# A change to a kernel

A Trainium2 kernel in raw Bass. Each change is traced through the code before it is run; then its result is given, and at the end why.

## The inputs

The reference program's inputs, by name, type and shape:

~~~text
x: float32 [4, 256, 256]
ctx_512: float32 [4, 256, 64]
g_xattn: float32 [1]
g_ffn: float32 [1]
L0_xattn_W0: float32 [8, 64, 32]
L0_xattn_a_self0: float32 [8, 32]
L0_xattn_a_neigh0: float32 [8, 32]
L0_xattn_b0: float32 [8, 32]
L0_xattn_W1: float32 [8, 256, 32]
L0_xattn_a_self1: float32 [8, 32]
L0_xattn_a_neigh1: float32 [8, 32]
L0_xattn_b1: float32 [8, 32]
L0_ffn_Wg1: float32 [8, 256]
L0_ffn_Wg2: float32 [8, 8]
L0_ffn_Wup: float32 [8, 128, 256]
L0_ffn_bup: float32 [8, 128]
L0_ffn_Wdown: float32 [8, 256, 128]
L0_ffn_bdown: float32 [8, 256]
~~~

## The kernel

This version passes the check below. Parts that the changes do not touch are left out, as marked.

~~~python
from contextlib import ExitStack
import numpy as np
import concourse.bass as bass
from concourse import mybir
ALU = mybir.AluOpType
ACT = mybir.ActivationFunctionType
AX = mybir.AxisListType
F32 = mybir.dt.float32
F32R = mybir.dt.float32r
BF16 = mybir.dt.bfloat16
I32 = mybir.dt.int32
U32 = mybir.dt.uint32
P = 128
B, N, D = 4, 256, 256
FIN = 64
H, FO = 8, 32
E, HE = 8, 128
T = B * N
NT = T // P
C = N // P
STEPS = B * E
PICK_LAG = 8
DOWN_LAG = PICK_LAG + 2
SILU_SLOTS = PICK_LAG + 1
HID_SLOTS = 3
WQ = 4
EQ = E // WQ
WARM_UP = 16
EPS = 1e-5
MASK = 1e10
LRELU = 0.2
PK_W0, PK_B0, PK_GATE, PK_BUP, PK_WG1, PK_WG2 = 0, 256, 258, 260, 268, 284
PK = PK_WG2 + E * E
def build(nc, x, ctx_in, ctx_t, small, w1, bias_2, b0_r, b1_r, wup, wdown, bdown_2, check_w, avec, out):
    with ExitStack() as stack:
        def sb(name, shape, dt=F32):
            return stack.enter_context(nc.sbuf_tensor(name, shape, dt))
        def sem(name):
            return stack.enter_context(nc.semaphore(name))
# ... lines 40 to 47 left out
        gates = sb("gates", [P, 2])
        w1_sb = sb("w1_sb", [P, C, H * FO])
        bias_sb = sb("bias_sb", [64, 2, H * FO])
        wup_sb = sb("wup_sb", [P, C, E * HE])
# ... lines 52 to 55 left out
        w0_hi, w0_lo = sb("w0_hi", [P, H * FO], F32R), sb("w0_lo", [P, H * FO], F32R)
        w1_hi, w1_lo = sb("w1_hi", [P, C, H * FO], F32R), sb("w1_lo", [P, C, H * FO], F32R)
        wup_hi, wup_lo = sb("wup_hi", [P, C, E * HE], F32R), sb("wup_lo", [P, C, E * HE], F32R)
        wdown_hi, wdown_lo = sb("wdown_hi", [P, E, D], F32R), sb("wdown_lo", [P, E, D], F32R)
# ... lines 60 to 74 left out
        twice = sb("twice", [P, B, N], F32R)
        elu_exp = sb("elu_exp", [P, B, C, N])
        h1 = sb("h1", [P, B, C, N])
        h1_hi, h1_lo = sb("h1_hi", [P, B, C, N], F32R), sb("h1_lo", [P, B, C, N], F32R)
# ... lines 79 to 97 left out
        xt_hi, xt_lo = sb("xt_hi", [P, B, C, N], F32R), sb("xt_lo", [P, B, C, N], F32R)
# ... lines 99 to 101 left out
        logits = sb("logits", [P, NT, E])
        ltop = sb("ltop", [P, NT, 8])
        lidx = sb("lidx", [P, NT, 8], U32)
        lidx_f = sb("lidx_f", [P, NT, 8])
        ldiff = sb("ldiff", [P, NT])
        lth = sb("lth", [P, NT])
        prob = sb("prob", [P, 2, NT])
        hit = sb("hit", [P, 2, NT, E])
        score = sb("score", [P, NT, E])
        score_hi = sb("score_hi", [P, NT, E], F32R)
        score_parts = sb("score_parts", [P, NT, 2 * E])
        score_t = sb("score_t", [2 * E, B, N], F32R)
        act_out = sb("act_out", [P, SILU_SLOTS, N])
        hid = sb("hid", [P, 2, N])
        hid_hi, hid_lo = sb("hid_hi", [P, HID_SLOTS, N], F32R), sb("hid_lo", [P, HID_SLOTS, N], F32R)
        out_sb = sb("out_sb", [P, NT, D])
        pick_f = out_sb[0:2 * E, 0:E * P // D, :].rearrange("k a (b n) -> k (a b) n", n=P)
        def slots(t):
            flat = t.rearrange("p b c n -> p (b c n)") if len(t.shape) == 4 else t.rearrange("p a b -> p (a b)")
            return [flat[:, k * C * N:(k + 1) * C * N].rearrange("p (c n) -> p c n", c=C) for k in range(4)]
        gz, gexp, pr, alpha_t = slots(elu_exp[:])
        sc, sc2, alpha, gh = slots(h1[:])
        feat, fprod, gh_t, spare_slot = slots(out_sb[:])
        mask, a01_bc, a23_bc, b_bc = slots(xn[:])
        gneg = fprod
# ... lines 127 to 137 left out
        bank = stack.enter_context(nc.psum_tensor("bank", [P, 8, 512], F32))
        TURN, ONCE, TWICE, FEAT0, FEAT1 = (2, 0, 2, 0), 4, 5, (6, 7, 6, 7), (1, 3, 6, 7)
        XT, ROUTE, UP, PICK, DOWN = 0, 2, (4, 5), (1, 3), (6, 7)
        x_in = [sem(f"x_in{b}") for b in range(B)]
        ctx_ld, small_ld, w1_ld, bias_ld, wup_ld, wdown_ld, bdown_ld, check_ld = (
            sem(n) for n in ("ctx_ld", "small_ld", "w1_ld", "bias_ld", "wup_ld", "wdown_ld", "bdown_ld", "check_ld"))
        raw_zero, ident_bf_rdy, ident_rdy, pick_raw, pick_rdy, consts_rdy, ones_r_rdy, gates_rdy, bias_zero = (
            sem(n) for n in ("raw_zero", "ident_bf_rdy", "ident_rdy", "pick_raw", "pick_rdy", "consts_rdy", "ones_r_rdy",
                             "gates_rdy", "bias_zero"))
        ctx_hi_rdy, ctx_lo_rdy, w0_hi_rdy, w0_lo_rdy, w1_hi_rdy, w1_lo_rdy, wup_hi_rdy, wup_lo_rdy = (
            sem(n) for n in ("ctx_hi_rdy", "ctx_lo_rdy", "w0_hi_rdy", "w0_lo_rdy", "w1_hi_rdy", "w1_lo_rdy", "wup_hi_rdy",
                             "wup_lo_rdy"))
        wdown_hi_rdy, wdown_lo_rdy, bdown_hi_rdy, bdown_lo_rdy, wg1_hi_rdy, wg1_lo_rdy, bias_hi_rdy, bias_rdy = (
# ... lines 151 to 155 left out
        feat0_mm, neg0_rdy, exp0_rdy, h1_rdy, h1_hi_rdy, h1_lo_rdy = (
            sem(n) for n in ("feat0_mm", "neg0_rdy", "exp0_rdy", "h1_rdy", "h1_hi_rdy", "h1_lo_rdy"))
        feat1_mm, neg1_rdy, exp1_rdy, elu1_rdy, xa_rdy = (
            sem(n) for n in ("feat1_mm", "neg1_rdy", "exp1_rdy", "elu1_rdy", "xa_rdy"))
        peaks_part, peaks_rdy, peaks_all_rdy, check_step, xsq_rdy, flag_step, good_rdy, flag_rdy = (
            sem(n) for n in ("peaks_part", "peaks_rdy", "peaks_all_rdy", "check_step", "xsq_rdy", "flag_step", "good_rdy",
                             "flag_rdy"))
        stat_rdy, mv_rdy, veps_rdy, rstd_rdy, xn_rdy, xt_mm, xt_hi_rdy, xt_lo_rdy = (
            sem(n) for n in ("stat_rdy", "mv_rdy", "veps_rdy", "rstd_rdy", "xn_rdy", "xt_mm", "xt_hi_rdy", "xt_lo_rdy"))
        gate_mm, gate_in_rdy, gate_h_rdy, logit_step, ldiff_rdy, lidx_rdy, lth_rdy, score_step, score_rdy, score_mm, score_t_rdy = (
            sem(n) for n in ("gate_mm", "gate_in_rdy", "gate_h_rdy", "logit_step", "ldiff_rdy", "lidx_rdy", "lth_rdy",
# ... lines 167 to 172 left out
                             "g_row_mm", "g_max", "g_exp"))
        g_alpha, g_alpha_mm, g_alpha_t, g_out_mm, g_z, g_neg, g_zexp, g_h, g_h_mm, g_h_t, g_xa = (
            sem(n) for n in ("g_alpha", "g_alpha_mm", "g_alpha_t", "g_out_mm", "g_z", "g_neg", "g_zexp", "g_h", "g_h_mm",
                             "g_h_t", "g_xa"))
        block = stack.enter_context(nc.Block())
        VEC_HEAD = 5
        VEC_LAYER = 4 + H * VEC_HEAD
        VEC_GRAPH = 6 + 2 * VEC_LAYER
        LOGIT_STEPS = 2 + C
        SCORE_STEPS = 9
        def pair(b):
            return slice(C * b, C * b + C)
        def turned_bank(b):
            return bank[:, TURN[b], 0:N].bitcast(BF16).rearrange("p (c n) -> p c n", c=C)
        def both(k):
            return bank[:, k, :].rearrange("p (c n) -> p c n", c=C)
        def quarter(q):
            return slice(q * EQ * HE, (q + 1) * EQ * HE), slice(q * EQ, (q + 1) * EQ)
        def on_general(eng, body):
            eng.wait_ge(flag_rdy, 1)
            v = eng.value_load(flag[0:1, 0:1])
            with eng.If(v != 0):
                body()
            with eng.Else():
                eng.wait_ge(flag_rdy, 1)
            eng.wait_ge(flag_rdy, 1)
        @block.sync
        def _(sp):
            def load_x(b):
                sp.dma_start(x_sb[:, pair(b), :], x[b].rearrange("(c p) d -> p c d", p=P)).then_inc(x_in[b], 16)
            load_x(0)
            load_x(1)
            sp.dma_start(small_sb[:], small).then_inc(small_ld, 16)
            sp.wait_ge(bias_zero, 1)
            sp.dma_start(bias_sb[0:33:32, :, :], bias_2).then_inc(bias_ld, 16)
            load_x(2)
            load_x(3)
            sp.dma_start(w1_sb[:], w1).then_inc(w1_ld, 16)
            sp.dma_start(wup_sb[:], wup).then_inc(wup_ld, 16)
            sp.dma_start(wdown_sb[:], wdown).then_inc(wdown_ld, 16)
            sp.dma_start(bdown_sb[:], bdown_2).then_inc(bdown_ld, 16)
            sp.dma_start(check_sb[:], check_w).then_inc(check_ld, 16)
            sp.dma_start(a_sb[:], avec.rearrange("k h o -> h k o")).then_inc(check_ld, 16)
            def store(run):
                for b in range(B):
                    sp.wait_ge(out_rdy, NT * run + C * (b + 1))
                    sp.dma_start(out[b].rearrange("(c p) d -> p c d", p=P), out_sb[:, pair(b), :]).then_inc(stored, 16)
                sp.wait_ge(stored, 16 * B * (run + 1))
            store(0)
            def general():
                sp.dma_start(b_bc[:, 0, :], b0_r.broadcast_to([P, H * FO])).then_inc(g_bc_ld, 16)
                sp.dma_start(b_bc[:, 1, :], b1_r.broadcast_to([P, H * FO])).then_inc(g_bc_ld, 16)
                for k in range(4):
                    sp.dma_start(a_bc[k][:, 0, :], avec[k].rearrange("h o -> (h o)").rearrange("(a n) -> a n", a=1)
                                 .broadcast_to([P, H * FO])).then_inc(g_bc_ld, 16)
                with sp.Fori(0, B) as b:
                    sp.wait_ge(g_xa, b + 1)
                    sp.dma_start(ctxt_b, ctx_t[:, bass.ds(b * N, N)]).then_inc(g_graph_ld, 16)
                store(1)
            on_general(sp, general)
        def row_power(pool, run, b):
            nb = run * B + b
            pool.wait_ge(mv_rdy, (nb + 1) * C)
            nc.gpsimd.tensor_scalar(veps[:, pair(b)], mv[:, pair(b), 1], EPS, None, ALU.add).then_inc(veps_rdy, 1)
            pool.wait_ge(veps_rdy, nb + 1)
            nc.gpsimd.tensor_tensor(rstd[:, pair(b)], veps[:, pair(b)], powers[:, 0:C], ALU.pow).then_inc(rstd_rdy, 1)
        def scores(pool, run, b):
            nb = run * B + b
            r = pair(b)
            done = [nb * SCORE_STEPS]
            def link(ins, chained=True):
                done[0] += 1
                ins.then_inc(score_step, 1)
                if chained:
                    pool.wait_ge(score_step, done[0])
            pool.wait_ge(lidx_rdy, C * (nb + 1))
            link(nc.gpsimd.tensor_copy(lidx_f[:, r, 0:2], lidx[:, r, 0:2]))
            pool.wait_ge(lth_rdy, nb + 1)
            link(nc.gpsimd.tensor_scalar(prob[:, 0, r], lth[:, r], 0.5, 0.5, ALU.mult, ALU.add), False)
            link(nc.gpsimd.tensor_scalar(prob[:, 1, r], lth[:, r], -0.5, 0.5, ALU.mult, ALU.add))
            for k in range(2):
                for t in range(C * b, C * b + C):
                    link(nc.gpsimd.tensor_scalar(hit[:, k, t, :], expert_no[:], lidx_f[:, t, k:k + 1], prob[:, k, t:t + 1],
                                                 ALU.is_equal, ALU.mult), k == 1 and t == C * b + C - 1)
            link(nc.gpsimd.tensor_tensor(score[:, r, :], hit[:, 0, r, :], hit[:, 1, r, :], ALU.add))
            link(nc.gpsimd.tensor_copy(score_hi[:, r, :], score[:, r, :]))
            if run >= 1:
                pool.wait_ge(score_mm, run * B)
            nc.gpsimd.tensor_copy(score_parts[:, r, 0:E], score_hi[:, r, :].bitcast(F32)).then_inc(score_rdy, 1)
            nc.gpsimd.tensor_tensor(score_parts[:, r, E:2 * E], score[:, r, :], score_hi[:, r, :].bitcast(F32),
                                    ALU.subtract).then_inc(score_rdy, 1)
            assert done[0] == (nb + 1) * SCORE_STEPS
        @block.gpsimd
        def _(pool):
# ... lines 267 to 286 left out
            for t in range(C * (B - 1), NT):
                pool.wait_ge(top_rdy, t + 1)
                nc.gpsimd.tensor_scalar(onehot[:, t, :], x_sb[:, t, :], top[:, t, 0:1], None, ALU.is_equal).then_inc(onehot_rdy, 1)
            pool.wait_ge(w1_hi_rdy, 1)
            nc.gpsimd.tensor_tensor(w1_lo[:], w1_sb[:], w1_hi[:].bitcast(F32), ALU.subtract).then_inc(w1_lo_rdy, 1)
            def wup_part(q):
                cols, _ = quarter(q)
                pool.wait_ge(wup_hi_rdy, q + 1)
                nc.gpsimd.tensor_tensor(wup_lo[:, :, cols], wup_sb[:, :, cols], wup_hi[:, :, cols].bitcast(F32),
                                        ALU.subtract).then_inc(wup_lo_rdy, 1)
            def wdown_part(q):
                _, es = quarter(q)
                pool.wait_ge(wdown_hi_rdy, q + 1)
                nc.gpsimd.tensor_tensor(wdown_lo[:, es, :], wdown_sb[:, es, :], wdown_hi[:, es, :].bitcast(F32),
                                        ALU.subtract).then_inc(wdown_lo_rdy, 1)
            wup_part(0)
            row_power(pool, 0, 0)
            wup_part(1)
            wup_part(2)
            scores(pool, 0, 0)
            row_power(pool, 0, 1)
            wup_part(3)
            row_power(pool, 0, 2)
            row_power(pool, 0, 3)
            for q in range(WQ):
                wdown_part(q)
            scores(pool, 0, 1)
            done = [0]
            def link(ins):
                done[0] += 1
                ins.then_inc(check_step, 1)
                pool.wait_ge(check_step, done[0])
            def tt(o, a, b, op):
                link(nc.gpsimd.tensor_tensor(o, a, b, op))
            def ts(o, a, *rest):
                link(nc.gpsimd.tensor_scalar(o, a, *rest))
            def check_bound():
# ... lines 324 to 353 left out
            check_bound()
            scores(pool, 0, 2)
            check_rows()
            scores(pool, 0, 3)
            def general():
                for b in range(B):
                    row_power(pool, 1, b)
                for b in range(B):
                    scores(pool, 1, b)
            on_general(pool, general)
        def act_xt(act, run, b):
            act.wait_ge(xt_mm, run * B + b + 1)
            nc.scalar.copy(xt_hi[:, b, :, :], both(XT)).then_inc(xt_hi_rdy, 1)
        def act_gate(act, run, b):
            act.wait_ge(gate_in_rdy, run * B + b + 1)
            nc.scalar.activation(gate_h[:, pair(b), :], gate_in[:, pair(b), :], ACT.Tanh).then_inc(gate_h_rdy, 1)
        def act_diff(act, run, b):
            act.wait_ge(ldiff_rdy, run * B + b + 1)
            nc.scalar.activation(lth[:, pair(b)], ldiff[:, pair(b)], ACT.Tanh, scale=0.5).then_inc(lth_rdy, 1)
        def act_silu(act, run, k):
            n = run * STEPS + k
            act.wait_ge(up_mm, n + 1)
            if n >= SILU_SLOTS:
                act.wait_ge(hid_rdy, n - SILU_SLOTS + 1)
            nc.scalar.activation(act_out[:, n % SILU_SLOTS, :], bank[:, UP[n % 2], 0:N], ACT.Silu,
                                 bias=bup_sb[:, k % E:k % E + 1]).then_inc(silu_rdy, 1)
        def act_hid(act, run, k):
            n = run * STEPS + k
            act.wait_ge(hid_rdy, n + 1)
            if n >= HID_SLOTS:
                act.wait_ge(down_mm, n - HID_SLOTS + 1)
            nc.scalar.copy(hid_hi[:, n % HID_SLOTS, :], hid[:, n % 2, :]).then_inc(hid_hi_rdy, 1)
        def act_experts(act, run, extra):
            for i in range(STEPS + PICK_LAG):
                b, e = i // E, i % E
                if i < STEPS:
                    act_silu(act, run, i)
                    if b >= 1 and e == 1:
                        act_gate(act, run, b)
                    if e == 1 + min(b, 1):
                        act_diff(act, run, b)
                for step in extra.get(i, ()):
                    step()
                if i >= PICK_LAG:
                    act_hid(act, run, i - PICK_LAG)
                if e == 4 and b + 1 < B:
                    act_xt(act, run, b + 1)
                if run == 0 and 12 <= i < 12 + NT:
                    t = i - 12
                    nc.scalar.activation(out_sq(t), x_sb[:, t, :], ACT.Square, accum_out=xsq[:, t:t + 1]).then_inc(xsq_rdy, 1)
        def out_sq(t):
            return h1[:, t // 2, t % 2, :]
        @block.scalar
        def _(act):
            act.dma_start(ctx_sb[:], ctx_in).then_inc(ctx_ld, 16)
            nc.scalar.preload_act_table(ACT.Exp)
            act.wait_ge(ctx_ld, 16)
            nc.scalar.copy(ctx_parts[:, :, 0:FIN], ctx_sb[:]).then_inc(ctx_hi_rdy, 1)
            def turned(b):
                act.wait_ge(turn_mm, b + 1)
                nc.scalar.copy(onehot_t[:, b, :, :], turned_bank(b)).then_inc(onehot_t_rdy, 1)
            def once_copy(b):
                act.wait_ge(once_mm, b + 1)
                nc.scalar.copy(once[:, b, :, :], bank[:, ONCE, 0:N].rearrange("p (c n) -> p c n", c=C)).then_inc(once_rdy, 1)
            def twice_copy(b):
                act.wait_ge(twice_mm, b + 1)
                nc.scalar.copy(twice[:, b, :], bank[:, TWICE, 0:N]).then_inc(twice_rdy, 1)
            def minus0(b):
                act.wait_ge(feat0_mm, b + 1)
                nc.scalar.activation(elu_exp[:, b, :, :], both(FEAT0[b]), ACT.Relu, scale=-1.0).then_inc(neg0_rdy, 1)
            def exp0(b):
                act.wait_ge(neg0_rdy, b + 1)
                nc.scalar.activation(elu_exp[:, b, :, :], elu_exp[:, b, :, :], ACT.Exp, scale=-1.0).then_inc(exp0_rdy, 1)
            def h1_part(b):
                act.wait_ge(h1_rdy, b + 1)
                nc.scalar.copy(h1_hi[:, b, :, :], h1[:, b, :, :]).then_inc(h1_hi_rdy, 1)
            def minus1(b):
                act.wait_ge(feat1_mm, b + 1)
                nc.scalar.activation(elu_exp[:, b, :, :], both(FEAT1[b]), ACT.Relu, scale=-1.0).then_inc(neg1_rdy, 1)
            def exp1(b):
                act.wait_ge(neg1_rdy, b + 1)
                nc.scalar.activation(elu_exp[:, b, :, :], elu_exp[:, b, :, :], ACT.Exp, scale=-1.0).then_inc(exp1_rdy, 1)
            def wup_part(q):
                cols, _ = quarter(q)
                act.wait_ge(wup_ld, 16)
                nc.scalar.copy(wup_hi[:, :, cols], wup_sb[:, :, cols]).then_inc(wup_hi_rdy, 1)
            def wdown_part(q):
                _, es = quarter(q)
                act.wait_ge(wdown_ld, 16)
                nc.scalar.copy(wdown_hi[:, es, :], wdown_sb[:, es, :]).then_inc(wdown_hi_rdy, 1)
            turned(0)
            act.wait_ge(small_ld, 16)
            nc.scalar.copy(w0_hi[:], w0_sb).then_inc(w0_hi_rdy, 1)
            once_copy(0)
            act.wait_ge(bias_ld, 16)
            nc.scalar.copy(bias_parts[:], bias_sb[:]).then_inc(bias_hi_rdy, 1)
            turned(1)
            twice_copy(0)
            once_copy(1)
            turned(2)
            nc.scalar.activation(gates[:], small_sb[:, PK_GATE:PK_BUP], ACT.Tanh).then_inc(gates_rdy, 1)
            minus0(0)
            exp0(0)
            act.wait_ge(w1_ld, 16)
            nc.scalar.copy(w1_hi[:], w1_sb[:]).then_inc(w1_hi_rdy, 1)
            twice_copy(1)
            once_copy(2)
            turned(3)
            h1_part(0)
            twice_copy(2)
            minus0(1)
            exp0(1)
            once_copy(3)
            wup_part(0)
            h1_part(1)
            minus1(0)
            twice_copy(3)
            exp1(0)
            minus0(2)
            exp0(2)
            minus0(3)
            h1_part(2)
            exp0(3)
            minus1(1)
            exp1(1)
            wup_part(1)
            h1_part(3)
            minus1(2)
            act_xt(act, 0, 0)
            exp1(2)
            wup_part(2)
            minus1(3)
            exp1(3)
            act_gate(act, 0, 0)
            act_experts(act, 0, {1: [lambda: wup_part(3)], **{3 + 2 * q: [lambda q=q: wdown_part(q)] for q in range(WQ)}})
            def general():
                with act.Fori(0, B) as b:
                    act.wait_ge(g_vec, b * VEC_GRAPH + 1)
                    nc.scalar.activation(grstd[:], gve[:], ACT.Sqrt).then_inc(g_sqrt, 1)
                    for l in range(2):
                        act.wait_ge(g_feat_mm, b * 2 + (l + 1))
                        nc.scalar.copy(feat, bank[:, 0, :]).then_inc(g_feat, 1)
                        with act.Fori(0, H) as h:
                            turn = b * (2 * H) + h + (l * H + 1)
                            act.wait_ge(g_max, turn)
                            for c in range(C):
                                nc.scalar.activation(pr[:, c, :], sc2[:, c, :], ACT.Exp, bias=nmax[:, c:c + 1],
                                                     accum_out=psum_p[:, c:c + 1]).then_inc(g_exp, 1)
                            act.wait_ge(g_alpha_mm, turn)
                            nc.scalar.copy(alpha_t, bank[:, 2, :]).then_inc(g_alpha_t, 1)
                        act.wait_ge(g_z, b * 2 + (l + 1))
                        nc.scalar.activation(gneg, gz, ACT.Relu, scale=-1.0).then_inc(g_neg, 1)
                        act.wait_ge(g_neg, b * 2 + (l + 1))
                        nc.scalar.activation(gexp, gneg, ACT.Exp, scale=-1.0).then_inc(g_zexp, 1)
                        if l == 0:
                            act.wait_ge(g_h_mm, b + 1)
                            nc.scalar.copy(gh_t, bank[:, 4, :]).then_inc(g_h_t, 1)
                act_xt(act, 1, 0)
                act_gate(act, 1, 0)
                act_experts(act, 1, {})
            on_general(act, general)
        def pe_xt(pe, run, b):
            nb = run * B + b
            if nb == 0:
                pe.wait_ge(ident_rdy, 1)
            else:
                pe.wait_ge(xt_lo_rdy, nb)
            pe.wait_ge(xn_rdy, C * (nb + 1))
            for c in range(C):
                for t in range(C):
                    mm = nc.tensor.transpose(both(XT)[:, c, t * P:(t + 1) * P], xn[:, C * b + t, c * P:(c + 1) * P], ident[:])
            mm.then_inc(xt_mm, 1)
        def pe_gate(pe, run, b):
            nb = run * B + b
            if nb == 0:
                pe.wait_ge(wg1_lo_rdy, 1)
            else:
                pe.wait_ge(score_t_rdy, nb)
            pe.wait_ge(xt_lo_rdy, nb + 1)
            for t in range(C):
                dst = bank[:, ROUTE, t * 2 * E:(t + 1) * 2 * E]
                for c in range(C):
                    nc.tensor.matmul(dst, xt_hi[:, b, c, t * P:(t + 1) * P], wg1_parts[:, c, :], start=(c == 0), stop=False)
                    mm = nc.tensor.matmul(dst, xt_lo[:, b, c, t * P:(t + 1) * P], wg1_parts[:, c, :],
                                          start=False, stop=(c == C - 1))
            mm.then_inc(gate_mm, 1)
        def pe_score(pe, run, b):
            pe.wait_ge(score_rdy, 2 * (run * B + b + 1))
            for t in range(C):
                mm = nc.tensor.transpose(bank[0:2 * E, ROUTE, t * P:(t + 1) * P], score_parts[:, C * b + t, :], ident[:])
            mm.then_inc(score_mm, 1)
        def pe_up(pe, run, k):
            n = run * STEPS + k
            b, e = k // E, k % E
            cols = slice(e * HE, (e + 1) * HE)
            if n >= 2:
                pe.wait_ge(silu_rdy, n - 1)
            if n < E and n % EQ == 0:
                pe.wait_ge(wup_lo_rdy, n // EQ + 1)
            dst = bank[:, UP[n % 2], 0:N]
            for c in range(C):
                nc.tensor.matmul(dst, wup_hi[:, c, cols], xt_hi[:, b, c, :], start=(c == 0), stop=False)
                nc.tensor.matmul(dst, wup_lo[:, c, cols], xt_hi[:, b, c, :], start=False, stop=False)
                mm = nc.tensor.matmul(dst, wup_hi[:, c, cols], xt_lo[:, b, c, :], start=False, stop=(c == C - 1))
            mm.then_inc(up_mm, 1)
        def pe_pick(pe, run, k):
            n = run * STEPS + k
            b, e = k // E, k % E
            if e == 0:
                pe.wait_ge(score_t_rdy, run * B + b + 1)
            if n == 0:
                pe.wait_ge(pick_rdy, 1)
            if n == 1:
                pe.wait_ge(elu1_rdy, 2)
            if n >= 2:
                pe.wait_ge(hid_rdy, n - 1)
            nc.tensor.matmul(bank[:, PICK[n % 2], 0:N], pick[:, e, :], score_t[:, b, :], start=True, stop=True).then_inc(pick_mm, 1)
        def pe_down(pe, run, k):
            n = run * STEPS + k
            b, e = k // E, k % E
            nb = run * B + b
            if n == 0:
                pe.wait_ge(bdown_lo_rdy, 1)
            if n < E and n % EQ == 0:
                pe.wait_ge(wdown_lo_rdy, n // EQ + 1)
            if e == 0 and nb < 2:
                pe.wait_ge(elu1_rdy, 3 + nb)
            if e == 0 and nb >= 2:
                pe.wait_ge(out_rdy, (nb - 1) * C)
            pe.wait_ge(hid_hi_rdy, n + 1)
            pe.wait_ge(hid_lo_rdy, n + 1)
            for t in range(C):
                dst = bank[:, DOWN[b % 2], t * D:(t + 1) * D]
                part = slice(t * P, (t + 1) * P)
                if e == 0:
                    nc.tensor.matmul(dst, score_t[:, b, part], bdown_hi[:], start=(t == 0), stop=False, skip_group_check=True)
                    nc.tensor.matmul(dst, score_t[:, b, part], bdown_lo[:], start=False, stop=False, skip_group_check=True)
                nc.tensor.matmul(dst, hid_hi[:, n % HID_SLOTS, part], wdown_hi[:, e, :], start=False, stop=False, skip_group_check=True)
                nc.tensor.matmul(dst, hid_hi[:, n % HID_SLOTS, part], wdown_lo[:, e, :], start=False, stop=False, skip_group_check=True)
                mm = nc.tensor.matmul(dst, hid_lo[:, n % HID_SLOTS, part], wdown_hi[:, e, :], start=False,
                                      stop=(e == E - 1), skip_group_check=True)
            mm.then_inc(down_mm, 1)
        def pe_experts(pe, run):
            for i in range(STEPS + DOWN_LAG):
                b, e = i // E, i % E
                if i < STEPS:
                    pe_up(pe, run, i)
                if PICK_LAG <= i < STEPS + PICK_LAG:
                    pe_pick(pe, run, i - PICK_LAG)
                if i >= DOWN_LAG:
                    pe_down(pe, run, i - DOWN_LAG)
                if e == 4 and b + 1 < B:
                    pe_xt(pe, run, b + 1)
                if e == 5 and b < B:
                    pe_score(pe, run, b)
                if e == 7 and b + 1 < B:
                    pe_gate(pe, run, b + 1)
        @block.tensor
        def _(pe):
            def turn(b):
                if b == 0:
                    pe.wait_ge(ident_bf_rdy, 1)
                if b >= 2:
                    pe.wait_ge(onehot_t_rdy, b - 1)
                pe.wait_ge(onehot_rdy, C * (b + 1))
                for i in range(C):
                    for j in range(C):
                        mm = nc.tensor.transpose(turned_bank(b)[:, j, i * P:(i + 1) * P],
                                                 onehot[:, C * b + i, j * P:(j + 1) * P], ident_bf[:])
                mm.then_inc(turn_mm, 1)
            def once_part(b):
                if b == 0:
                    pe.wait_ge(ctx_lo_rdy, 1)
                else:
                    pe.wait_ge(once_rdy, b)
                pe.wait_ge(onehot_t_rdy, b + 1)
                for i in range(C):
                    for j in range(C):
                        mm = nc.tensor.matmul(bank[:, ONCE, i * P:(i + 1) * P], onehot_t[:, b, j, i * P:(i + 1) * P],
                                              ctx_parts[:, C * b + j, :], start=(j == 0), stop=(j == C - 1))
                mm.then_inc(once_mm, 1)
            def twice_part(b):
                if b >= 1:
                    pe.wait_ge(twice_rdy, b)
                pe.wait_ge(once_rdy, b + 1)
                for j in range(C):
                    mm = nc.tensor.matmul(bank[:, TWICE, 0:N], once[:, b, j, :], onehot_t[:, b, j, :],
                                          start=(j == 0), stop=(j == C - 1))
                mm.then_inc(twice_mm, 1)
            def feat0(b):
# ... lines 644 to 649 left out
                for c in range(C):
                    dst = bank[:, FEAT0[b], c * N:(c + 1) * N]
                    nc.tensor.matmul(dst, bias_parts[:, 0, c * P:(c + 1) * P], ones_r[:], start=True, stop=False)
                    nc.tensor.matmul(dst, w0_hi[:, c * P:(c + 1) * P], twice[:, b, :], start=False, stop=False)
                    mm = nc.tensor.matmul(dst, w0_lo[:, c * P:(c + 1) * P], twice[:, b, :], start=False, stop=True)
                mm.then_inc(feat0_mm, 1)
            def feat1(b):
# ... lines 657 to 659 left out
                for t in range(C):
                    dst = bank[:, FEAT1[b], t * D:(t + 1) * D]
                    nc.tensor.matmul(dst, ones_r[:, 0:P], bias_parts[:, 1, :], start=True, stop=False)
                    for c in range(C):
                        rows = slice(t * P, (t + 1) * P)
                        nc.tensor.matmul(dst, h1_hi[:, b, c, rows], w1_hi[:, c, :], start=False, stop=False)
                        nc.tensor.matmul(dst, h1_hi[:, b, c, rows], w1_lo[:, c, :], start=False, stop=False)
                        mm = nc.tensor.matmul(dst, h1_lo[:, b, c, rows], w1_hi[:, c, :], start=False, stop=(c == C - 1))
# ... lines 668 to 694 left out
            def general():
                with pe.Fori(0, B) as b:
                    for l in range(2):
                        if l == 0:
                            pe.wait_ge(g_graph_ld, b * 16 + 16)
                        else:
                            pe.wait_ge(g_h_t, b + 1)
                        for j in range(C):
                            dst = bank[:, 0, j * D:(j + 1) * D]
                            if l == 0:
                                mm = nc.tensor.matmul(dst, ctxt_b[:, j * P:(j + 1) * P], w0_sb[0:FIN, :], start=True, stop=True)
                            else:
                                for c in range(C):
                                    mm = nc.tensor.matmul(dst, gh_t[:, c, j * P:(j + 1) * P], w1_sb[:, c, :],
                                                          start=(c == 0), stop=(c == C - 1))
                        mm.then_inc(g_feat_mm, 1)
                        with pe.Fori(0, H) as h:
                            turn = b * (2 * H) + h + (l * H + 1)
                            pe.wait_ge(g_diag, turn)
                            for j in range(C):
                                mm = nc.tensor.matmul(bank[:, 1, j * P:(j + 1) * P], ones[:], diag[:, j, :],
                                                      start=True, stop=True)
                            mm.then_inc(g_row_mm, 1)
                            pe.wait_ge(g_alpha, turn * 2)
                            for i in range(C):
                                for j in range(C):
                                    mm = nc.tensor.transpose(bank[:, 2, j * N + i * P:j * N + (i + 1) * P],
                                                             alpha[:, i, j * P:(j + 1) * P], ident[:])
                            mm.then_inc(g_alpha_mm, 1)
                            pe.wait_ge(g_alpha_t, turn)
                            for i in range(C):
                                for j in range(C):
                                    mm = nc.tensor.matmul(bank[:, 3, bass.ds(h * FO + i * D, FO)],
                                                          alpha_t[:, j, i * P:(i + 1) * P],
                                                          feat[:, j, bass.ds(h * FO, FO)],
                                                          start=(j == 0), stop=(j == C - 1))
                            mm.then_inc(g_out_mm, 1)
                        if l == 0:
                            pe.wait_ge(g_h, b * 2 + 1)
                            for i in range(C):
                                for c in range(C):
                                    mm = nc.tensor.transpose(bank[:, 4, c * N + i * P:c * N + (i + 1) * P],
                                                             gh[:, i, c * P:(c + 1) * P], ident[:])
                            mm.then_inc(g_h_mm, 1)
                pe_xt(pe, 1, 0)
                pe_gate(pe, 1, 0)
                pe_experts(pe, 1)
            on_general(pe, general)
        def dve_stats(dve, run, b):
            for t in range(C * b, C * b + C):
                nc.vector.bn_stats(stat[:, t, :], xa[:, t, :]).then_inc(stat_rdy, 1)
            for t in range(C * b, C * b + C):
                dve.wait_ge(stat_rdy, NT * run + t + 1)
                nc.vector.bn_aggr(mv[:, t, :], stat[:, t, :]).then_inc(mv_rdy, 1)
        def dve_norm(dve, run, b):
            dve.wait_ge(rstd_rdy, run * B + b + 1)
            for t in range(C * b, C * b + C):
                nc.vector.tensor_scalar(xn[:, t, :], xa[:, t, :], mv[:, t, 0:1], rstd[:, t:t + 1],
                                        ALU.subtract, ALU.mult).then_inc(xn_rdy, 1)
        def dve_xt(dve, run, b):
            dve.wait_ge(xt_hi_rdy, run * B + b + 1)
            nc.vector.tensor_tensor(xt_lo[:, b, :, :], both(XT), xt_hi[:, b, :, :].bitcast(F32), ALU.subtract).then_inc(xt_lo_rdy, 1)
        def dve_gate_sum(dve, run, b):
            dve.wait_ge(gate_mm, run * B + b + 1)
            nc.vector.tensor_reduce(gate_in[:, pair(b), :],
                                    bank[:, ROUTE, 0:C * 2 * E].rearrange("p (t k e) -> p t e k", t=C, k=2),
                                    AX.X, ALU.add).then_inc(gate_in_rdy, 1)
        def dve_logits(dve, run, b):
            nb = run * B + b
            r = pair(b)
            done = [nb * LOGIT_STEPS]
            def link(ins, chained=True):
                done[0] += 1
                ins.then_inc(logit_step, 1)
                if chained:
                    dve.wait_ge(logit_step, done[0])
            dve.wait_ge(gate_h_rdy, nb + 1)
            link(nc.vector.tensor_tensor(gate_prod[:],
                                         gate_h[:, r, :].rearrange("p t (a k) -> p t a k", a=1).broadcast_to([P, C, E, E]),
                                         wg2_sb.rearrange("p (a e) k -> p a e k", a=1).broadcast_to([P, C, E, E]), ALU.mult))
            link(nc.vector.tensor_reduce(logits[:, r, :], gate_prod[:], AX.X, ALU.add))
            for t in range(C * b, C * b + C):
                link(nc.vector.max(ltop[:, t, :], logits[:, t, :]), t == C * b + C - 1)
            nc.vector.tensor_tensor(ldiff[:, r], ltop[:, r, 0], ltop[:, r, 1], ALU.subtract).then_inc(ldiff_rdy, 1)
            for t in range(C * b, C * b + C):
                nc.vector.max_index(lidx[:, t, :], ltop[:, t, :], logits[:, t, :]).then_inc(lidx_rdy, 1)
            assert done[0] == (nb + 1) * LOGIT_STEPS
        def dve_scores(dve, run, b):
            dve.wait_ge(score_mm, run * B + b + 1)
            nc.vector.tensor_copy(score_t[:, b, :], bank[0:2 * E, ROUTE, 0:N]).then_inc(score_t_rdy, 1)
        def dve_weigh(dve, run, k):
            n = run * STEPS + k
            dve.wait_ge(silu_rdy, n + 1)
            dve.wait_ge(pick_mm, n + 1)
            if n >= 2:
                dve.wait_ge(hid_hi_rdy, n - 1)
                dve.wait_ge(hid_lo_rdy, n - 1)
            nc.vector.tensor_tensor(hid[:, n % 2, :], act_out[:, n % SILU_SLOTS, :], bank[:, PICK[n % 2], 0:N],
                                    ALU.mult).then_inc(hid_rdy, 1)
        def dve_weigh_lo(dve, run, k):
            n = run * STEPS + k
            dve.wait_ge(hid_hi_rdy, n + 1)
            if n >= HID_SLOTS:
                dve.wait_ge(down_mm, n - HID_SLOTS + 1)
            nc.vector.tensor_tensor(hid_lo[:, n % HID_SLOTS, :], hid[:, n % 2, :], hid_hi[:, n % HID_SLOTS, :].bitcast(F32),
                                    ALU.subtract).then_inc(hid_lo_rdy, 1)
        def dve_finish(dve, run, b):
            dve.wait_ge(down_mm, (run * B + b + 1) * E)
            if run == 1 and b == 0:
                dve.wait_ge(stored, 16 * B)
            for t in range(C):
                nc.vector.scalar_tensor_tensor(out=out_sb[:, C * b + t, :], in0=bank[:, DOWN[b % 2], t * D:(t + 1) * D],
                                               scalar=gates[:, 1:2], in1=xa[:, C * b + t, :],
                                               op0=ALU.mult, op1=ALU.add).then_inc(out_rdy, 1)
        def dve_experts(dve, run, extra):
            for i in range(STEPS + PICK_LAG + 1):
                b, e = i // E, i % E
                if e == 0 and 1 <= b < B:
                    dve_gate_sum(dve, run, b)
                if PICK_LAG <= i < STEPS + PICK_LAG:
                    dve_weigh(dve, run, i - PICK_LAG)
                if i > PICK_LAG:
                    dve_weigh_lo(dve, run, i - PICK_LAG - 1)
                if e == 1 and 1 <= b < B:
                    dve_logits(dve, run, b)
                for step in extra.get(i, ()):
                    step()
                if e == 3 and b >= 2:
                    dve_finish(dve, run, b - 2)
                if e == 5 and b + 1 < B:
                    dve_xt(dve, run, b + 1)
                if e == 6 and b < B:
                    dve_scores(dve, run, b)
                if e == 7 and b + 2 < B:
                    dve_norm(dve, run, b + 2)
            dve_finish(dve, run, B - 1)
        @block.vector
        def _(dve):
            nc.vector.memset(ones_r[:].bitcast(F32), 1.0).then_inc(ones_r_rdy, 1)
            nc.vector.memset(bias_sb[:], 0.0).then_inc(bias_zero, 1)
            nc.vector.memset(peaks[:], 0.0).then_inc(peaks_part, 1)
            def rows_top(b):
                dve.wait_ge(x_in[b], 16)
                for t in range(C * b, C * b + C):
                    nc.vector.max(top[:, t, :], x_sb[:, t, :]).then_inc(top_rdy, 1)
                for t in range(C * b, C * b + C if b < B - 1 else C * b):
                    dve.wait_ge(top_rdy, t + 1)
                    nc.vector.tensor_scalar(onehot[:, t, :], x_sb[:, t, :], top[:, t, 0:1], None,
                                            ALU.is_equal).then_inc(onehot_rdy, 1)
            def elu0(b):
                dve.wait_ge(exp0_rdy, b + 1)
                nc.vector.scalar_tensor_tensor(out=h1[:, b, :, :], in0=elu_exp[:, b, :, :], scalar=-1.0,
                                               in1=both(FEAT0[b]), op0=ALU.add, op1=ALU.max).then_inc(h1_rdy, 1)
            def elu0_lo(b):
                dve.wait_ge(h1_hi_rdy, b + 1)
                nc.vector.tensor_tensor(h1_lo[:, b, :, :], h1[:, b, :, :], h1_hi[:, b, :, :].bitcast(F32),
                                        ALU.subtract).then_inc(h1_lo_rdy, 1)
            def elu1(b):
                dve.wait_ge(exp1_rdy, b + 1)
                nc.vector.scalar_tensor_tensor(out=elu_exp[:, b, :, :], in0=elu_exp[:, b, :, :], scalar=-1.0,
                                               in1=both(FEAT1[b]), op0=ALU.add, op1=ALU.max).then_inc(elu1_rdy, 1)
            def gated(b):
                dve.wait_ge(elu1_rdy, b + 1)
                if b == 0:
                    dve.wait_ge(gates_rdy, 1)
                nc.vector.scalar_tensor_tensor(out=xa[:, pair(b), :], in0=elu_exp[:, b, :, :], scalar=gates[:, 0:1],
                                               in1=x_sb[:, pair(b), :], op0=ALU.mult, op1=ALU.add).then_inc(xa_rdy, 1)
            def stats(b):
                dve.wait_ge(xa_rdy, b + 1)
                dve_stats(dve, 0, b)
            rows_top(0)
# ... lines 866 to 891 left out
            elu1(0)
            gated(0)
            elu0(2)
            stats(0)
            elu0_lo(2)
            elu0(3)
            dve_norm(dve, 0, 0)
            elu1(1)
            elu0_lo(3)
            gated(1)
            dve_xt(dve, 0, 0)
            elu1(2)
            gated(2)
            dve_gate_sum(dve, 0, 0)
            elu1(3)
            dve_logits(dve, 0, 0)
            gated(3)
            def check_peaks():
                w0t = check_sb[:, 0:C * FIN].rearrange("p (c k) -> p c k", c=C)
                w1t = check_sb[:, C * FIN:].rearrange("p (c k) -> p c k", c=C)
                dve.wait_ge(check_ld, 32)
                dve.wait_ge(peaks_part, 1)
                nc.vector.tensor_reduce(peaks[:, 0:1], ctx_sb[:], AX.XY, ALU.max, apply_absolute_value=True).then_inc(peaks_part, 1)
                nc.vector.tensor_reduce(colsum[:, 0:2], w0t, AX.X, ALU.add, apply_absolute_value=True).then_inc(peaks_part, 1)
                nc.vector.tensor_reduce(colsum[:, 2:4], w1t, AX.X, ALU.add, apply_absolute_value=True).then_inc(peaks_part, 1)
                nc.vector.tensor_reduce(peaks[0:H, 3:7], a_sb[:], AX.X, ALU.add, apply_absolute_value=True).then_inc(peaks_part, 1)
                nc.vector.tensor_reduce(peaks[:, 7:8], b0_sb, AX.X, ALU.max, apply_absolute_value=True).then_inc(peaks_part, 1)
                dve.wait_ge(peaks_part, 6)
                nc.vector.tensor_reduce(peaks[:, 1:3], colsum[:].rearrange("p (k c) -> p k c", c=2), AX.X, ALU.max
                                        ).then_inc(peaks_rdy, 1)
            def check_flag():
                dve.wait_ge(good_rdy, 1)
                nc.vector.tensor_reduce(flag_f[:], good_all[:], AX.X, ALU.min).then_inc(flag_step, 1)
                dve.wait_ge(flag_step, 1)
                nc.vector.tensor_scalar(flag_f[:], flag_f[:], float(P), None, ALU.is_lt).then_inc(flag_step, 1)
                dve.wait_ge(flag_step, 2)
                nc.vector.tensor_copy(flag[:], flag_f[:]).then_inc(flag_rdy, 1)
            dve_experts(dve, 0, {0: [lambda: stats(1)], 1: [lambda: stats(2)], 2: [lambda: dve_norm(dve, 0, 1)],
                                 3: [lambda: stats(3)], 11: [check_peaks],
                                 STEPS: [check_flag]})
            def general():
                nc.vector.memset(nmax[:], 0.0).then_inc(g_xa, 1)
                for t in range(NT):
                    nc.vector.bn_stats(xstat[:, t, :], x_sb[:, t, :]).then_inc(g_stat, 1)
                for t in range(NT):
                    dve.wait_ge(g_stat, t + 1)
                    nc.vector.bn_aggr(xmv[:, t, :], xstat[:, t, :]).then_inc(g_mv, 1)
                dve.wait_ge(g_mv, NT)
                with dve.Fori(0, B) as b:
                    def link(ins, base):
                        ins.then_inc(g_vec, 1)
                        dve.wait_ge(g_vec, base)
# ... lines 944 to 954 left out
                    for l in range(2):
# ... lines 956 to 965 left out
                        with dve.Fori(0, H) as h:
# ... lines 967 to 973 left out
                            for i in range(C):
                                link(nc.vector.tensor_scalar(sc[:, i, :], bank[:, 1, 0:N], att[:, 0, i, bass.ds(h, 1)],
                                                             None, ALU.add), h0 + (1 + i))
                            link(nc.vector.scalar_tensor_tensor(out=sc2, in0=sc, scalar=LRELU, in1=sc,
# ... lines 978 to 1004 left out
_OUT = ("out", (B, N, D))
def kernel(x, ctx_512, g_xattn, g_ffn, L0_xattn_W0, L0_xattn_a_self0, L0_xattn_a_neigh0, L0_xattn_b0, L0_xattn_W1,
# ... lines 1007 to 1010 left out
    def a(v):
        return np.asarray(v)
    def by_partition(v):
        return v.reshape(-1, P, v.shape[-1]).transpose(1, 0, 2).reshape(P, -1)
# ... lines 1015 to 1044 left out
    for name, v in arrays.items():
        feed[f"in_{name}"] = np.ascontiguousarray(v)
        args.append(nc.dram_tensor(f"in_{name}", v.shape, mybir.dt.from_np(v.dtype), kind="ExternalInput").ap())
    args.append(nc.dram_tensor(_OUT[0], _OUT[1], F32, kind="ExternalOutput").ap())
# ... lines 1049 to 1056 left out
~~~

## The check

Each version is built for the chip and then run in the instruction-level simulator with its race detector on. The run must end, and the outputs must be finite and agree with the reference within bounds. A version can fail by a data race, a semaphore race, a deadlock, NaN or inf, wrong values, a read of memory that it has not written, or a refusal by the build. The simulator fills memory that was never written with NaN and refuses most reads of bytes that still belong to an earlier tile.

## Change 1, to the kernel above

~~~diff
--- before.py
+++ after.py
@@ -20,9 +20,9 @@
 C = N // P
 STEPS = B * E
 PICK_LAG = 8
-DOWN_LAG = PICK_LAG + 2
-SILU_SLOTS = PICK_LAG + 1
-HID_SLOTS = 3
+DOWN_LAG = PICK_LAG + 3
+SILU_SLOTS = PICK_LAG + 2
+HID_SLOTS = 4
 WQ = 4
 EQ = E // WQ
 WARM_UP = 16
@@ -111,7 +111,7 @@
         score_hi = sb("score_hi", [P, NT, E], F32R)
         score_parts = sb("score_parts", [P, NT, 2 * E])
         score_t = sb("score_t", [2 * E, B, N], F32R)
-        act_out = sb("act_out", [P, SILU_SLOTS, N])
+        act_more = sb("act_more", [P, SILU_SLOTS - B * C, N])
         hid = sb("hid", [P, 2, N])
         hid_hi, hid_lo = sb("hid_hi", [P, HID_SLOTS, N], F32R), sb("hid_lo", [P, HID_SLOTS, N], F32R)
         out_sb = sb("out_sb", [P, NT, D])
@@ -182,6 +182,9 @@
         SCORE_STEPS = 9
         def pair(b):
             return slice(C * b, C * b + C)
+        def act_out(n):
+            k = n % SILU_SLOTS
+            return elu_exp[:, k // C, k % C, :] if k < B * C else act_more[:, k - B * C, :]
         def turned_bank(b):
             return bank[:, TURN[b], 0:N].bitcast(BF16).rearrange("p (c n) -> p c n", c=C)
         def both(k):
@@ -303,12 +306,13 @@
             row_power(pool, 0, 0)
             wup_part(1)
             wup_part(2)
-            scores(pool, 0, 0)
             row_power(pool, 0, 1)
             wup_part(3)
+            scores(pool, 0, 0)
             row_power(pool, 0, 2)
+            wdown_part(0)
             row_power(pool, 0, 3)
-            for q in range(WQ):
+            for q in range(1, WQ):
                 wdown_part(q)
             scores(pool, 0, 1)
             done = [0]
@@ -375,7 +379,9 @@
             act.wait_ge(up_mm, n + 1)
             if n >= SILU_SLOTS:
                 act.wait_ge(hid_rdy, n - SILU_SLOTS + 1)
-            nc.scalar.activation(act_out[:, n % SILU_SLOTS, :], bank[:, UP[n % 2], 0:N], ACT.Silu,
+            elif n % C == 0 and n < B * C:
+                act.wait_ge(xa_rdy, n // C + 1)
+            nc.scalar.activation(act_out(n), bank[:, UP[n % 2], 0:N], ACT.Silu,
                                  bias=bup_sb[:, k % E:k % E + 1]).then_inc(silu_rdy, 1)
         def act_hid(act, run, k):
             n = run * STEPS + k
@@ -388,9 +394,9 @@
                 b, e = i // E, i % E
                 if i < STEPS:
                     act_silu(act, run, i)
-                    if b >= 1 and e == 1:
+                    if b >= 1 and e == 2:
                         act_gate(act, run, b)
-                    if e == 1 + min(b, 1):
+                    if e == (3 if b >= 1 else 1):
                         act_diff(act, run, b)
                 for step in extra.get(i, ()):
                     step()
@@ -451,11 +457,11 @@
             twice_copy(0)
             once_copy(1)
             turned(2)
+            act.wait_ge(w1_ld, 16)
+            nc.scalar.copy(w1_hi[:], w1_sb[:]).then_inc(w1_hi_rdy, 1)
             nc.scalar.activation(gates[:], small_sb[:, PK_GATE:PK_BUP], ACT.Tanh).then_inc(gates_rdy, 1)
             minus0(0)
             exp0(0)
-            act.wait_ge(w1_ld, 16)
-            nc.scalar.copy(w1_hi[:], w1_sb[:]).then_inc(w1_hi_rdy, 1)
             twice_copy(1)
             once_copy(2)
             turned(3)
@@ -482,10 +488,11 @@
             act_xt(act, 0, 0)
             exp1(2)
             wup_part(2)
+            wup_part(3)
             minus1(3)
             exp1(3)
             act_gate(act, 0, 0)
-            act_experts(act, 0, {1: [lambda: wup_part(3)], **{3 + 2 * q: [lambda q=q: wdown_part(q)] for q in range(WQ)}})
+            act_experts(act, 0, {2 + 2 * q: [lambda q=q: wdown_part(q)] for q in range(WQ)})
             def general():
                 with act.Fori(0, B) as b:
                     act.wait_ge(g_vec, b * VEC_GRAPH + 1)
@@ -550,6 +557,8 @@
                 pe.wait_ge(silu_rdy, n - 1)
             if n < E and n % EQ == 0:
                 pe.wait_ge(wup_lo_rdy, n // EQ + 1)
+            if e == 0:
+                pe.wait_ge(xt_lo_rdy, run * B + b + 1)
             dst = bank[:, UP[n % 2], 0:N]
             for c in range(C):
                 nc.tensor.matmul(dst, wup_hi[:, c, cols], xt_hi[:, b, c, :], start=(c == 0), stop=False)
@@ -600,14 +609,14 @@
                     pe_up(pe, run, i)
                 if PICK_LAG <= i < STEPS + PICK_LAG:
                     pe_pick(pe, run, i - PICK_LAG)
+                if e == 0 and 1 <= b < B:
+                    pe_gate(pe, run, b)
                 if i >= DOWN_LAG:
                     pe_down(pe, run, i - DOWN_LAG)
                 if e == 4 and b + 1 < B:
                     pe_xt(pe, run, b + 1)
-                if e == 5 and b < B:
+                if e == 7 and b < B:
                     pe_score(pe, run, b)
-                if e == 7 and b + 1 < B:
-                    pe_gate(pe, run, b + 1)
         @block.tensor
         def _(pe):
             def turn(b):
@@ -789,7 +798,7 @@
             if n >= 2:
                 dve.wait_ge(hid_hi_rdy, n - 1)
                 dve.wait_ge(hid_lo_rdy, n - 1)
-            nc.vector.tensor_tensor(hid[:, n % 2, :], act_out[:, n % SILU_SLOTS, :], bank[:, PICK[n % 2], 0:N],
+            nc.vector.tensor_tensor(hid[:, n % 2, :], act_out(n), bank[:, PICK[n % 2], 0:N],
                                     ALU.mult).then_inc(hid_rdy, 1)
         def dve_weigh_lo(dve, run, k):
             n = run * STEPS + k
@@ -809,24 +818,24 @@
         def dve_experts(dve, run, extra):
             for i in range(STEPS + PICK_LAG + 1):
                 b, e = i // E, i % E
-                if e == 0 and 1 <= b < B:
-                    dve_gate_sum(dve, run, b)
                 if PICK_LAG <= i < STEPS + PICK_LAG:
                     dve_weigh(dve, run, i - PICK_LAG)
                 if i > PICK_LAG:
                     dve_weigh_lo(dve, run, i - PICK_LAG - 1)
                 if e == 1 and 1 <= b < B:
+                    dve_gate_sum(dve, run, b)
+                if e == 2 and 1 <= b < B:
                     dve_logits(dve, run, b)
                 for step in extra.get(i, ()):
                     step()
-                if e == 3 and b >= 2:
+                if e == 4 and b >= 2:
                     dve_finish(dve, run, b - 2)
                 if e == 5 and b + 1 < B:
                     dve_xt(dve, run, b + 1)
-                if e == 6 and b < B:
+                if e == 6 and b + 2 < B:
+                    dve_norm(dve, run, b + 2)
+                if e == 7 and b < B:
                     dve_scores(dve, run, b)
-                if e == 7 and b + 2 < B:
-                    dve_norm(dve, run, b + 2)
             dve_finish(dve, run, B - 1)
         @block.vector
         def _(dve):
@@ -901,11 +910,12 @@
             gated(1)
             dve_xt(dve, 0, 0)
             elu1(2)
-            gated(2)
+            stats(1)
             dve_gate_sum(dve, 0, 0)
             elu1(3)
             dve_logits(dve, 0, 0)
-            gated(3)
+            gated(2)
+            dve_norm(dve, 0, 1)
             def check_peaks():
                 w0t = check_sb[:, 0:C * FIN].rearrange("p (c k) -> p c k", c=C)
                 w1t = check_sb[:, C * FIN:].rearrange("p (c k) -> p c k", c=C)
@@ -926,8 +936,7 @@
                 nc.vector.tensor_scalar(flag_f[:], flag_f[:], float(P), None, ALU.is_lt).then_inc(flag_step, 1)
                 dve.wait_ge(flag_step, 2)
                 nc.vector.tensor_copy(flag[:], flag_f[:]).then_inc(flag_rdy, 1)
-            dve_experts(dve, 0, {0: [lambda: stats(1)], 1: [lambda: stats(2)], 2: [lambda: dve_norm(dve, 0, 1)],
-                                 3: [lambda: stats(3)], 11: [check_peaks],
+            dve_experts(dve, 0, {0: [lambda: gated(3)], 1: [lambda: stats(2)], 2: [lambda: stats(3)], 11: [check_peaks],
                                  STEPS: [check_flag]})
             def general():
                 nc.vector.memset(nmax[:], 0.0).then_inc(g_xa, 1)
~~~

### Trace

1. Hunks in order.
 - Constants: DOWN_LAG 11, SILU_SLOTS 10, HID_SLOTS 4.
 - `act_out` tensor becomes `act_more` [P,2,N]; a new function `act_out(n)` puts slots 0-7 in `elu_exp`, 8-9 in `act_more`.
 - Pool order: `scores(0,0)` after `row_power(0,1)` and `wup_part(3)`; `wdown_part(0)` before `row_power(0,3)`.
 - `act_silu`: new wait on `xa_rdy` for n = 0, 2, 4, 6.
 - ACT: `act_gate` at e=2, `act_diff` at e=3 for b≥1; `w1_hi` earlier; `wup_part(3)` before the experts; `wdown_part` at i = 2, 4, 6, 8.
 - PE: `pe_up` waits `xt_lo_rdy` at e=0; `pe_gate(b)` at e=0 of b; `pe_score` at e=7.
 - DVE: gate sum e=1, logits e=2, finish e=4, norm e=6, scores e=7; `stats(1)` and `dve_norm(0,1)` in the prologue, `gated(3)` at i=0, `stats(2)` and `stats(3)` at i=1 and i=2.

2. Shapes and space. `elu_exp[:, k // C, k % C, :]` is [P,256] F32 for k = 0..7, and `act_more[:, k - 8, :]` covers k = 8, 9. The ACT output and DVE input stay SBUF F32 of the same shape; DVE's other input is one PSUM bank, so only one PSUM tensor input. Start partition stays 0. Per partition, 9 KiB of `act_out` becomes 2 KiB, and `hid_hi` plus `hid_lo` grow by 2 KiB. The total falls.

3. Does Silu overwrite ELU data still needed? Slots 0 and 1 are `elu_exp[:,0]`. Its last prologue reader is `gated(0)`, which increments `xa_rdy`. n=0 waits for 1 before writing c=0, and n=1 follows on the same queue. n=2, 4, 6 wait for 2, 3, 4; `gated` runs in order 0, 1, 2, 3, so each value names its batch. `exp1` and `minus1` precede `elu1(b)` through `exp1_rdy`, and `gated(b)` waits for `elu1_rdy`. The earlier ACT accesses are therefore covered by the same completion chain.

4. Reuse of slots: n=8, 9 have fresh storage. n=10 returns to slot 0 and waits `hid_rdy >= 1`, the multiply that read n=0. n=31 uses slot 1, last used by 21, and waits for 22, which is exact. For run 1, n=32 uses slot 2, waits for 23, and 22 was its previous use.

5. Does the general path collide, since `gz, gexp, pr, alpha_t` are also `elu_exp`? DVE enters general only after all 32 weighs. Each weigh waited for its Silu. ACT writes `pr` after `g_max`, and it has already waited for `hid_rdy` 32 in `act_hid`. On return, Silu n=32 waits `up_mm`; that `pe_up` now waits `xt_lo_rdy` 5, a DVE run-1 increment, and `xn_rdy` 10 lies behind the general graph too. PE's own `alpha_t` reads precede those matmuls. The middle of DVE's general body is left out; its order was not altered by the diff.

6. Prologue deadlock through `dve_norm(dve, 0, 1)`? It needs `rstd_rdy` 2. Pool's `row_power(0,1)` needs `mv_rdy` 4 from `stats(1)`, placed earlier on DVE after `gated(1)`. Ahead of it on Pool are `wup_part(1)` and `(2)`, needing `wup_hi_rdy` 3, from ACT after `exp1(2)`, which depends on `feat1_mm` and not on this norm. The old Pool order, with `scores(0,0)` in front, would have reached back to ACT's expert loop; the new one does not. `dve_logits(0)` needs `gate_h_rdy` 1, from `act_gate(0,0)` before the experts.

7. Can ACT at n=4 or n=6 wait on DVE that waits on ACT? `gated(2)` stands before the norm, and `gated(3)` is DVE's first action at i=0. `stats(2)` and `stats(3)` wait only for `xa_rdy` 3 and 4 and for DVE's own `stat_rdy`. DVE first waits for expert ACT work at i=5: `dve_xt(1)` needs `xt_hi_rdy` 2 from ACT i=4. ACT i=4 needs `xa_rdy` 3, already made, and `xt_mm` 2 from PE i=4, which needs `xn_rdy` 4, also made. No cycle there.

8. DVE i=6: `dve_norm(2)` needs `rstd_rdy` 3. Pool must finish `wup_part(3)` (ACT prologue), `scores(0,0)` (`lidx_rdy` 2, `lth_rdy` 1 from ACT i=1) and `row_power(0,2)` (`mv_rdy` 6, DVE i=1). DVE i=7 needs `score_mm` 1; PE i=7 issues it after `pe_up(7)`, needing `silu_rdy` 6 and `wup_lo_rdy` 4, which Pool gives before `scores(0,0)`.

9. Middle trips. PE i=8: up needs `silu_rdy` 7 and `xt_lo_rdy` 2; pick 0 needs `score_t_rdy` 1 (DVE i=7); then gate 1. DVE i=8 weighs 0; i=9 sums gate 1. ACT i=10: Silu 10, then `act_gate(1)`, before `act_hid(2)`. DVE i=10: weigh 2, low part 1 (hid_hi 2 from ACT i=9), logits 1 after `gate_h_rdy` 2. ACT i=11 reads `ldiff_rdy` 2. PE i=11 down 0 needs hid high/low 1 and `wdown_lo_rdy` 1: satisfiable from ACT i=2 and Pool. Later `wdown_hi` parts come at ACT i=4, 6, 8, ahead of need.

10. Is the larger lag matched by HID slots? `act_hid(4)` at ACT i=12 needs `down_mm` 1, made at PE i=11. `dve_weigh_lo(4)` at i=13 needs the same. PE i=12 needs `silu_rdy` 11, ACT i=10, and pick 4 needs `hid_rdy` 3. With three slots the wait would land one trip sooner; four agrees with lag 11. The `hid` pair itself is protected by `hid_hi_rdy` and `hid_lo_rdy` n-1.

11. Batch changes: PE i=15 score 1 needs Pool `scores(0,1)`, which has `lth_rdy` 2 from ACT i=11 and wdown parts from ACT i=8. DVE i=15 copies it and PE i=16 picks. Pool's scores 2 and 3 come after check code; `check_bound` and `check_rows` are left out. Printed inputs arrive at DVE i=11 and ACT i=12..19, before the score transposes at PE i=23 and 31.

12. PSUM. ROUTE: gate b waits `score_t_rdy` nb, so DVE has read scores b-1; score b waits `score_rdy`, downstream of the gate sum. The Trainium skill's PSUM page calls for semaphore guards per bank and quadrant, and both turns have them. XT: `pe_xt` waits `xt_lo_rdy`, which follows the ACT read. PICK bank 1 at n=0 follows `score_t_rdy`, later on DVE than `elu1(0)`; bank 3 waits `elu1_rdy` 2. DOWN banks 6 and 7 wait 3 and 4.

13. Tail: down 16 at PE i=27 needs `out_rdy` 2, given at DVE i=20 after `down_mm` 8 (PE i=18). Down 24 at i=35 needs 4, from DVE i=28, whose `down_mm` 16 is PE i=26. Finish 2 at DVE i=36 needs 24 (PE i=34). Low part 31 at i=40 needs `down_mm` 28 (PE i=38). PE runs to i=42 for down 31, then finish 3.

14. The early `w1_hi` copy waits only for SP's load, and that queue needs just `bias_zero` from DVE's opening memset, so nothing on ACT is required for it. `feat0` and `feat1` waits are left out, but `w1_hi_rdy` merely rises sooner.

15. Forecast: the version should pass. The riskiest new access is Silu writing into `elu_exp`; `act.wait_ge(xa_rdy, n // C + 1)` orders it after the last ELU read, and the `hid_rdy` wait orders every reuse. Remaining doubt lies in the omitted general and check lines.

Verdict before the run: it passes the check (chance of passing: 88 in 100).

### Result

The version passed the check.

## Why change 1 passed

A near version failed with a data race:

~~~text
RaceCondition: Single-core race (core 0)
READ(xt_lo) without proper synchronization with prior op WRITE(xt_lo) which is DVE instruction #71, but this READ is only synchronized with DVE instructions through #62.
Prior Instruction I-2737 : DVE TensorTensor wait:S[xt_hi_rdy]>=2 out=[dt.float32r@xt_lo_set+512:[[2048, 128], [1, 512]]] in=[dt.float32@bank_set:[[4096, 128], [1, 512]], dt.float32@xt_hi_set+512:[[2048, 128], [1, 512]]] op=AluOpType.subtract  update:S[xt_lo_rdy]++1
[cut]
~~~

From that version to this one:

~~~diff
--- before.py
+++ after.py
@@ -558,4 +558,6 @@
             if n < E and n % EQ == 0:
                 pe.wait_ge(wup_lo_rdy, n // EQ + 1)
+            if e == 0:
+                pe.wait_ge(xt_lo_rdy, run * B + b + 1)
             dst = bank[:, UP[n % 2], 0:N]
             for c in range(C):
~~~

The order is most easily lost where `pe_gate` moves. Before the change, PE ran `pe_gate(pe, run, b + 1)` at e == 7. Its `pe.wait_ge(xt_lo_rdy, nb + 1)` therefore stood ahead of the next batch's `pe_up`, which reads `xt_lo[:, b, c, :]` with no wait of its own on that tensor.

The change runs `pe_gate(pe, run, b)` at e == 0, after `pe_up`. For batch 1, `pe_up` at i = 8 would have only `silu_rdy` 7. That covers `xt_hi`, since ACT's `act_xt` at i = 4 precedes Silu 6, but it does not cover DVE's subtraction into `xt_lo`, issued at DVE i = 5. The added `pe.wait_ge(xt_lo_rdy, run * B + b + 1)` asks for 2 and closes this.

The near version lacks exactly that wait. Its message names the write with `S[xt_hi_rdy]>=2` at `xt_lo_set+512`, which is batch 1, as DVE #71, while the read is synchronized only through #62. The reader is not named; likely it is the `xt_lo` matmul of `pe_up` for k = 8. The deciding rule, that a read of what another engine wrote must be synchronized with that engine through the writing instruction, comes from the message. The new wait adds no cycle: `dve_xt` for batch 1 needs PE work only up to i = 4.

The trace in hindsight. The forecast was right. Step 9 listed the deciding value, "up needs `silu_rdy` 7 and `xt_lo_rdy` 2", but no step noted that moving `pe_gate` takes its earlier wait away from `pe_up`; step 15 named the `elu_exp` reuse as the riskiest access instead. Steps 3, 4 and 10 close the slot reuse correctly, and steps 6 to 8 and 13 the possible cycles.



Steps 5, 11 and 14 rested partly on left-out lines: the middle of `general`, `check_bound` and `check_rows`, and the waits of `feat0` and `feat1`. The pass settles those doubts for the simulated run only; whether that run took the general path is not shown, and a chip run is not run.

To carry over. When a block that begins with a wait is moved later on its queue, list the instructions it used to precede and check that each still has a wait reaching the writer of what it reads, here `pe_up` reading `xt_lo`.
